# A change to a kernel

A Trainium2 kernel in raw Bass. Each change is traced through the code before it is run; then its result is given, and at the end why.

## The kernel

This version passes the check below. Parts that the changes do not touch are left out, as marked.

~~~python
from contextlib import ExitStack
import concourse.bass as bass
from concourse import mybir
F32 = mybir.dt.float32
F32R = mybir.dt.float32r
BF16 = mybir.dt.bfloat16
U8 = mybir.dt.uint8
U32 = mybir.dt.uint32
ALU = mybir.AluOpType
ACT = mybir.ActivationFunctionType
AX_X = mybir.AxisListType.X
P = 128
BIG = float(2 ** 100)
EPS = 1e-5
def xattn_moe_kernel(nc, x, ctx_in, attn_mask, key_mask, Wq, bq, Wk, bk, Wv, bv, Wo, bo,
                     router_w, router_b, expert_w, expert_b, out):
    B, T, D = x.shape
    S = ctx_in.shape[1]
    E = router_w.shape[1]
    H = 16
    DK = D // H
    SCALE = 1.0 / float(DK) ** 0.5
    KC = D // P
    TH = T // P
    HC = H // KC
    G = 4
    NF = H // 2
    NM = TH * H // G
    NT = B * TH
    SB = B - 2
    NS = SB * TH
    NB = NS + E - 1
    EP = E // 2
    NU = TH * EP
    HR = 8
    es = ExitStack()
    scr_h = nc.dram_tensor("sorted_h", [NB * P, D], F32).ap()
    scr_y = nc.dram_tensor("sorted_y", [NB * P, D], F32).ap()
    with es:
        def sb(name, shape, dt=F32):
            return es.enter_context(nc.sbuf_tensor(name, shape, dt))
        def sem(name):
            return es.enter_context(nc.semaphore(name))
# ... lines 44 to 66 left out
        XR = B
# ... lines 68 to 91 left out
        PR = 4
# ... lines 93 to 146 left out
        ps = [es.enter_context(nc.psum_tensor(f"ps{i}", [P, 512], F32)) for i in range(8)]
        TR, PJ, OV = ps[0], ps[1], ps[7]
        MX = [ps[2], ps[3]]
        ST = [ps[4], ps[5]]
        RT = ps[6]
# ... lines 152 to 155 left out
        WB = [MX[0], MX[1], ST[0], ST[1]]
        S_ = {}
        def s(name):
            if name not in S_:
                S_[name] = sem(name)
            return S_[name]
        for n in ("d_w d_e d_bias d_z d_c0 d_c1 d_k0 d_k1 d_out d_sc "
                  "c_pool c_dve p_w p_dn v_dn a_T a_tb a_dT a_w v_w g_eH g_e "
                  "g_r1 g_r2 p_xT p_q p_cT p_k p_v p_st p_pv p_mx p_T p_ot p_on p_op p_hT p_lg p_lt p_dT p_bs p_y "
                  "a_xH a_qH a_cH a_kH a_kb a_exp a_onH a_hH a_lg a_le "
                  "v_ve1 v_xn v_xL v_qL v_cL v_kL v_kbL v_va v_tb v_mx v_ov v_on v_rd v_onL v_x1 v_ve2 v_hn v_hL v_lc v_lg v_dsp v_acc v_y "
                  "a_ov g_xbo v_cum v_rk a_r v_r p_rk v_be v_idx p_bT a_bH v_bL p_by a_y v_fin "
                  "dve").split() + [f"d_x{b}" for b in range(B)] + [f"d_hb{i}" for i in range(HR)] + [f"d_gy{i}" for i in range(NS)] + [f"d_ys{i}" for i in range(HR)]:
            s(n)
        block = es.enter_context(nc.Block())
        ITER = range(-2, B + 2)
        MAXIMA = [[0, 1], [2], [3], [4], [5], [6], [7], []]
        def hidden_buf(b):
            return (xH, xL) if b == B - 1 else (hH, hL)
        UB = [OV, ST[0], ST[1]] + [OV] * (NU - 3) + [(OV, PJ, TR)[n % 3] for n in range(NU)]
        def unit(u):
            b, n = SB + u // NU, u % NU
            return b, n // TH, n % TH, UB[u]
        TURN = [MX[0][:, 0:D], MX[1][:, 0:D]]
        PROD = [ST[0][:, 0:D], ST[1][:, 0:D]]
        @block.sync
        def _(sp):
            def load(b):
                sp.dma_start(xr[:, b, :, :], x[b].rearrange("(h p) d -> p h d", p=P)).then_inc(s(f"d_x{b}"), 16)
                if b >= 2:
                    sp.wait_ge(s("p_cT"), b - 1)
                sp.dma_start(ctxs[:, b % 2, :], ctx_in[b]).then_inc(s(f"d_c{b % 2}"), 16)
                if b >= 2:
                    sp.wait_ge(s("v_tb"), b - 1)
                sp.dma_start(kp8[:, b % 2, :], key_mask[b].partition_broadcast(P)).then_inc(s(f"d_k{b % 2}"), 16)
            load(0)
            for i, w in enumerate((Wq, Wk, Wv, Wo)):
                sp.dma_start(w_nat[:, i, :, :], w.rearrange("(k p) d -> p k d", p=P)).then_inc(s("d_w"), 16)
            sp.dma_start(bq_c[:, :], bq.rearrange("(m p) -> p m", p=P), allow_slow_non_contiguous=True).then_inc(s("d_bias"), 16)
            sp.dma_start(bk_c[:, :], bk.rearrange("(m p) -> p m", p=P), allow_slow_non_contiguous=True).then_inc(s("d_bias"), 16)
            sp.dma_start(am8[:, :, :], attn_mask.rearrange("(h p) s -> p h s", p=P)).then_inc(s("d_bias"), 16)
            sp.dma_start(bo_b[:, :], bo.partition_broadcast(P)).then_inc(s("d_bias"), 16)
            sp.dma_start(bv_b[:, :], bv.partition_broadcast(P)).then_inc(s("d_bias"), 16)
            sp.dma_start(rb_b[:, :], router_b.partition_broadcast(P)).then_inc(s("d_bias"), 16)
            sp.dma_start(eb[:, :], expert_b).then_inc(s("d_bias"), 16)
            sp.dma_start(r_nat[:, :, :], router_w.rearrange("(k p) e -> p k e", p=P)).then_inc(s("d_bias"), 16)
            load(1)
            sp.dma_start(e_nat[:, :, :], expert_w.rearrange("e (k p) d -> k p e d", p=P)[0]).then_inc(s("d_e"), 16)
            sp.wait_ge(s("c_dve"), 3)
            sp.dma_start(scr_h.rearrange("(p n) d -> p n d", p=P),
                         zer[:, :].unsqueeze(1).to_broadcast([P, NB, D])).then_inc(s("d_z"), 16)
            load(2)
            load(3)
            sp.wait_ge(s("g_e"), EP)
            sp.dma_start(e_nat[:, :, :], expert_w.rearrange("e (k p) d -> k p e d", p=P)[1]).then_inc(s("d_e"), 16)
            for b in range(4, B):
                load(b)
            def load_block(j):
                if j >= HR:
                    sp.wait_ge(s("p_bT"), j - HR + 1)
                sp.dma_start(hb[:, j % HR, :], scr_h[j * P:(j + 1) * P, :]).then_inc(s(f"d_hb{j % HR}"), 16)
            def store_block(j):
                sp.wait_ge(s("a_y"), j + 1)
                sp.dma_start(scr_y[j * P:(j + 1) * P, :], yb[:, j % HR, :]).then_inc(s(f"d_ys{j % HR}"), 16)
            sp.wait_ge(s("g_e"), KC * EP)
            sp.wait_ge(s("d_sc"), 16 * NS)
            for j in range(HR):
                load_block(j)
            for j in range(NB):
                if j + HR < NB:
                    load_block(j + HR)
                store_block(j)
            for t in list(range(NS, NT)) + list(range(NS)):
                if t < NS:
                    sp.wait_ge(s("v_fin"), t + 1)
                else:
                    sp.wait_ge(s("v_dn"), (t // TH - SB) * NU + (EP - 1) * TH + t % TH + 1)
                sp.dma_start(out[t // TH, (t % TH) * P:(t % TH + 1) * P, :], xr[:, t // TH, t % TH, :]).then_inc(s("d_out"), 16)
            sp.wait_ge(s("d_out"), 16 * NT)
        @block.gpsimd
        def _(pool):
            c = s("c_pool")
            pool.memset(identf[:, :], 0.0).then_inc(c, 1)
            pool.memset(identb[:, :], 0.0).then_inc(c, 1)
            pool.memset(sel[:, :, :], 0.0).then_inc(c, 1)
            pool.memset(ind[:, :], 1.0).then_inc(c, 1)
            pool.memset(mhalf[:, :], -0.5).then_inc(c, 1)
            pool.iota(iota8[:, :], pattern=[[1, E]], base=0, channel_multiplier=0,
                      allow_small_or_imprecise_dtypes=True).then_inc(c, 1)
            pool.memset(utri[:, :], 1.0).then_inc(c, 1)
            pool.memset(tri8[:, :, :], 1.0).then_inc(c, 1)
            pool.memset(onesb[:, :], 1.0).then_inc(c, 1)
            pool.iota(j128[:, :], pattern=[[P, NS]], base=0, channel_multiplier=0,
                      allow_small_or_imprecise_dtypes=True).then_inc(c, 1)
            pool.iota(jblk[:, :], pattern=[[1, NB]], base=0, channel_multiplier=0,
                      allow_small_or_imprecise_dtypes=True).then_inc(c, 1)
            pool.wait_ge(c, 11)
            for m in (identf, identb):
                pool.affine_select(out=m[:, :], in_=m[:, :], compare_op=ALU.not_equal, fill=1.0,
                                   base=0, pattern=[[-1, P]], channel_multiplier=1).then_inc(c, 1)
            pool.affine_select(out=sel[:, :, :], in_=sel[:, :, :], compare_op=ALU.not_equal, fill=1.0,
                               base=0, pattern=[[0, HC], [-1, S]], channel_multiplier=1).then_inc(c, 1)
            pool.affine_select(out=ind[:, :], in_=ind[:, :], compare_op=ALU.is_ge, fill=0.0,
                               base=0, pattern=[[-DK, HC]], channel_multiplier=1).then_inc(c, 1)
            pool.wait_ge(c, 15)
            pool.affine_select(out=sel[:, :, :], in_=sel[:, :, :], compare_op=ALU.not_equal, fill=1.0,
                               base=-S, pattern=[[-1, HC], [0, S]], channel_multiplier=1).then_inc(c, 1)
            pool.affine_select(out=ind[:, :], in_=ind[:, :], compare_op=ALU.is_ge, fill=0.0,
                               base=DK - 1, pattern=[[DK, HC]], channel_multiplier=-1).then_inc(c, 1)
            pool.affine_select(out=utri[:, :], in_=utri[:, :], compare_op=ALU.is_gt, fill=0.0,
                               base=0, pattern=[[1, P]], channel_multiplier=-1).then_inc(c, 1)
            pool.affine_select(out=tri8[:, :, :], in_=tri8[:, :, :], compare_op=ALU.is_gt, fill=0.0,
                               base=0, pattern=[[1, E], [-1, E]], channel_multiplier=0).then_inc(c, 1)
            def rsqrt1(b):
                pool.wait_ge(s("v_ve1"), b + 1)
                if b >= 1:
                    pool.wait_ge(s("v_xn"), b)
                pool.tensor_tensor(rs1[:, :], ve1[:, :], mhalf[:, :], ALU.pow).then_inc(s("g_r1"), 1)
            def add_bo(b):
                pool.wait_ge(s("v_xn"), b + 1)
                pool.tensor_tensor(xr[:, b, :, :], xr[:, b, :, :], bo_b[:, :].unsqueeze(1).to_broadcast([P, TH, D]),
                                   ALU.add).then_inc(s("g_xbo"), 1)
            def rsqrt2(b):
                pool.wait_ge(s("v_ve2"), b + 1)
                if b >= 1:
                    pool.wait_ge(s("v_hn"), b)
                pool.tensor_tensor(rs2[:, :], ve2[:, :], mhalf[:, :], ALU.pow).then_inc(s("g_r2"), 1)
            def scatter():
                pool.wait_ge(s("v_idx"), 1)
                pool.wait_ge(s("d_z"), 16)
                for t in range(NS):
                    pool.indirect_dma_start(scr_h, bass.IndirectOffsetOnAxis(ap=slot[:, t:t + 1], axis=0),
                                            hn[:, t, :], None).then_inc(s("d_sc"), 16)
            def gather():
                for i in range(HR):
                    pool.wait_ge(s(f"d_ys{i}"), 16 * len([j for j in range(NB) if j % HR == i]))
                for t in range(NS):
                    pool.indirect_dma_start(gy[:, t, :], None, scr_y,
                                            bass.IndirectOffsetOnAxis(ap=slot[:, t:t + 1], axis=0)).then_inc(s(f"d_gy{t}"), 16)
            def split_experts(n):
                k, e0 = n // EP, 2 * (n % EP)
                pool.wait_ge(s("d_e"), 16 * (k + 1))
                pool.tensor_copy(eH[:, k, e0:e0 + 2, :], e_nat[:, e0:e0 + 2, :]).then_inc(s("g_eH"), 1)
                pool.wait_ge(s("g_eH"), n + 1)
                pool.tensor_tensor(eL[:, k, e0:e0 + 2, :], e_nat[:, e0:e0 + 2, :],
                                   eH[:, k, e0:e0 + 2, :].bitcast(F32), ALU.subtract).then_inc(s("g_e"), 1)
            rsqrt1(0)
            pool.wait_ge(s("d_bias"), 16 * 8)
            add_bo(0)
            for i in ITER:
                if 0 < i + 2 < B:
                    rsqrt1(i + 2)
                    add_bo(i + 2)
                for n in {-2: [0, 1], -1: [2, 3], 1: [4], 2: [5], 3: [6], 4: [7]}.get(i, []):
                    split_experts(n)
                if 0 <= i - 1 < B:
                    rsqrt2(i - 1)
                if i - 2 == SB - 1:
                    scatter()
            gather()
        DENSE = {B: [[], [0], [1], [2], [], [3], [4], [5]],
                 B + 1: [[6], [7], [8], [9], [10], [11], [12], [13]]}
        SUMS = {B: [[], [], [], [], [], [0, 1, 2, 3], [4], [5]],
                B + 1: [[6], [7], [], [], [8, 9], [10, 11], [12], [13]]}
        STEPS = {B: [[], [], [], [], [], [0, 1, 2], [3, 4, 5], [6, 7, 8]],
                 B + 1: [[9, 10, 11], [12, 13, 14], [15, 16,17], [18, 19], [], [], [], []]}
        def at(table, i, f):
            return table[i][f] if i in table else []
        def left(table, n):
            return range(max(sum(table[B + 1], [])) + 1, n)
        RTb = RT[:, 0:KC * T // 2].bitcast(BF16).rearrange("p (c t) -> p c t", c=KC)
        @block.tensor
        def _(pe):
            pe.wait_ge(s("c_pool"), 19)
            for i in range(4):
                pe.wait_ge(s("d_w"), 64)
                for kin in range(KC):
                    for ko in range(KC):
                        t = pe.transpose(WB[i][:, kin * D + ko * P:kin * D + (ko + 1) * P],
                                         w_nat[:, i, ko, kin * P:(kin + 1) * P], identf[:, :])
                t.then_inc(s("p_w"), 1)
            def three(out_ap, l, r):
                n = 0
                for k in range(KC):
                    for a, c in ((l[0], r[0]), (l[0], r[1]), (l[1], r[0])):
                        n += 1
                        t = pe.matmul(out_ap, a(k), c(k), start=(n == 1), stop=(n == 3 * KC))
                return t
            def turn4(src):
                for k in range(KC):
                    for h in range(TH):
                        t = pe.transpose(TRk[:, k, h * P:(h + 1) * P], src(h, k), identf[:, :])
                return t
            def a_ctx_turn(b):
                pe.wait_ge(s(f"d_c{b % 2}"), 16 * (b // 2 + 1))
                for k in range(KC):
                    t = pe.transpose(TR[:, k * S:(k + 1) * S], ctxs[:, b % 2, k * P:(k + 1) * P], identf[0:S, 0:S])
                t.then_inc(s("p_cT"), 1)
            def a_keys(b):
                pe.wait_ge(s("v_cL"), b + 1)
                for m in range(KC):
                    t = three(PJ[:, m * S:(m + 1) * S],
                              (lambda k: wH[:, 1, k, m * P:(m + 1) * P], lambda k: wL[:, 1, k, m * P:(m + 1) * P]),
                              (lambda k: cH[:, k, :], lambda k: cL[:, k, :]))
                t.then_inc(s("p_k"), 1)
            def a_values(b):
                t = three(TR[0:S, 0:D], (lambda k: cH[:, k, :], lambda k: cL[:, k, :]),
                          (lambda k: wH[:, 2, k, :], lambda k: wL[:, 2, k, :]))
                t.then_inc(s("p_v"), 1)
            def a_x_turn(b):
                pe.wait_ge(s("v_xn"), b + 1)
                turn4(lambda h, k: xn[:, h, k * P:(k + 1) * P]).then_inc(s("p_xT"), 1)
            def a_queries(b):
                pe.wait_ge(s("v_xL"), b + 1)
                for m in range(KC):
                    t = three(PJk[:, m, :],
                              (lambda k: wH[:, 0, k, m * P:(m + 1) * P], lambda k: wL[:, 0, k, m * P:(m + 1) * P]),
                              (lambda k: xH[:, k, :], lambda k: xL[:, k, :]))
                t.then_inc(s("p_q"), 1)
            def mx(b, i):
                h, c, q = i // 4, (i // 2) % 2, i % 2
                if i == 0:
                    pe.wait_ge(s("a_kb"), b + 1)
                    pe.wait_ge(s("v_tb"), b + 1)
                    pe.wait_ge(s("a_qH"), KC * (b + 1))
                n = NM * b + i
                if n >= 2:
                    pe.wait_ge(s("v_mx"), n - 1)
                o = MX[i % 2][:, 0:G * S]
                hd = c * HC + q * G
                pe.matmul(o, qH[:, b % 3, c, h * P:(h + 1) * P], kbH[:, b % 3, hd:hd + G, :], start=True, stop=False)
                pe.matmul(o, identb[:, :], tb[:, b % 2, h, 0, 0:S].unsqueeze(1).to_broadcast([P, G, S]),
                          start=False, stop=True).then_inc(s("p_mx"), 1)
            def turn_bias(b):
                pe.wait_ge(s("v_mx"), NM * (b + 1))
                pe.wait_ge(s("a_tb"), b + 1)
                for c in range(KC):
                    for h in range(TH):
                        t = pe.transpose(RTb[:, c, h * P:(h + 1) * P], tb[:, b % 2, h, c, :], identb[:, :])
                t.then_inc(s("p_T"), 1)
            def st(b, f):
                n = NF * b + f
                if f == 0:
                    pe.wait_ge(s("a_T"), b + 1)
                    pe.wait_ge(s("v_kbL"), b + 1)
                    pe.wait_ge(s("v_qL"), b + 1)
                if n >= 2:
                    pe.wait_ge(s("a_exp"), n - 1)
                for j in range(2):
                    hd = 2 * f + j
                    c = hd // HC
                    o = ST[f % 2][0:S, j * T:(j + 1) * T]
                    pe.matmul(o, kbH[:, b % 3, hd, :], qH[:, b % 3, c, :], start=True, stop=False)
                    pe.matmul(o, kbL[:, b % 2, hd, :], qH[:, b % 3, c, :], start=False, stop=False)
                    pe.matmul(o, kbH[:, b % 3, hd, :], qL[:, b % 3, c, :], start=False, stop=False)
                    t = pe.matmul(o, sel[:, hd % HC, :], tT[:, b % 2, c, :], start=False, stop=True)
                t.then_inc(s("p_st"), 1)
            def pv(b, g):
                pe.wait_ge(s("a_exp"), NF * b + 2 * g + 2)
                pe.wait_ge(s("v_va"), b + 1)
                if g % 2 == 0 and (b or g):
                    pe.wait_ge(s("a_ov"), 2 * b + g // 2)
                for j in range(G):
                    hd = G * g + j
                    t = pe.matmul(OVg[32 * j:32 * j + 32, g % 2, :], va[:, b % 3, hd, :, :],
                                  pr[:, (hd // 2) % PR, hd % 2, :], start=True, stop=True)
                t.then_inc(s("p_pv"), 1)
            def c_out_turn(b):
                pe.wait_ge(s("a_ov"), 2 * b + 2)
                for h, bank in enumerate((TR, PJ)):
                    if h == 0:
                        read("v_va", b + 3)
                        read("v_hL", b - 1)
                    else:
                        read("v_kL", b + 3)
                    for g in range(H // G):
                        t = pe.transpose(bank[:, g * P:(g + 1) * P], ou[:, g, h * P:(h + 1) * P], identf[:, :])
                    t.then_inc(s("p_ot"), 1)
            def c_norm_turn(b):
                pe.wait_ge(s("v_on"), TH * (b + 1))
                turn4(lambda h, k: on[:, h, k * P:(k + 1) * P]).then_inc(s("p_on"), 1)
            def c_project(b):
                pe.wait_ge(s("v_onL"), b + 1)
                for h in range(TH):
                    t = three(PJk[:, h, :],
                              (lambda k: oH[:, k, h * P:(h + 1) * P], lambda k: oL[:, k, h * P:(h + 1) * P]),
                              (lambda k: wH[:, 3, k, :], lambda k: wL[:, 3, k, :]))
                t.then_inc(s("p_op"), 1)
            def c_hidden_turn(b):
                pe.wait_ge(s("v_hn"), b + 1)
                turn4(lambda h, k: hn[:, TH * b + h, k * P:(k + 1) * P]).then_inc(s("p_hT"), 1)
            def c_logits(b):
                pe.wait_ge(s("v_hL"), b + 1)
                hi, lo = hidden_buf(b)
                t = three(RT[0:E, 0:T], (lambda k: rH[:, k, :], lambda k: rL[:, k, :]),
                          (lambda k: hi[:, k, :], lambda k: lo[:, k, :]))
                t.then_inc(s("p_lg"), 1)
            def r_turn(b):
                pe.wait_ge(s("a_lg"), b + 1)
                for h in range(TH):
                    t = pe.transpose(RT[:, h * E:(h + 1) * E], lgT[:, h * P:(h + 1) * P], identf[0:E, 0:E])
                t.then_inc(s("p_lt"), 1)
            def r_gates_turn(b):
                pe.wait_ge(s("v_dsp"), b + 1)
                for h in range(TH):
                    t = pe.transpose(RT[0:E, h * P:(h + 1) * P], dsp[:, b % 2, h, :], identf[:, :])
                t.then_inc(s("p_dT"), 1)
            def r_bias(b):
                for h in range(TH):
                    t = pe.matmul(RTk[:, h, :], dT[:, h * P:(h + 1) * P], eb[:, :], start=True, stop=True)
                t.then_inc(s("p_bs"), 1)
            def r_ranks():
                n = NS * E
                pe.matmul(RT[:, 0:n], utri[:, :], oh[:, 0:NS, :], start=True, stop=False)
                pe.matmul(RT[:, 0:n], onesb[:, :], cum[:, 0:NS, :], start=False, stop=True)
                pe.matmul(RT[:, n:n + E], onesb[:, :], cum[:, NS, :], start=True, stop=True).then_inc(s("p_rk"), 1)
            experts = {}
            def load_experts(js):
                for j in js:
                    if j == 0:
                        pe.wait_ge(s("v_be"), 1)
                    if j < NB:
                        experts[j] = pe.value_load(be[0:1, j:j + 1], min_val=0, max_val=E - 1)
            def block_step(j):
# ... lines 480 to 517 left out
            def read(name, b, per=1):
                if 0 <= b < B:
                    pe.wait_ge(s(name), per * (b + 1))
            a_ctx_turn(0)
            for i in ITER:
                A, M, C, R = i + 2, i + 1, i - 1, i - 2
                isA, isM, isS, isC, isR = (0 <= n < B for n in (A, M, i, C, R))
                for f in range(NF):
                    if isS and f:
                        st(i, f)
                    if f == 6 and i + 3 < B:
                        read("v_onL", C)
                        read("v_xL", A)
                        a_ctx_turn(i + 3)
                    if isM:
                        for n in MAXIMA[f]:
                            mx(M, n)
                    if f == 3 and isA:
                        read("v_va", A)
                        if isC:
                            pe.wait_ge(s("v_on"), TH * C + 1)
                        a_x_turn(A)
                    if f == 0:
                        if isC:
                            pv(C, 3)
                        if isA:
                            read("v_x1", R)
                            read("v_qL", M)
# ... lines 546 to 550 left out
                    if f == 1:
                        if isA:
                            read("v_hL", R)
                            a_values(A)
                        if isR:
                            read("a_T", i)
                            read("v_acc", R - 1)
# ... lines 558 to 560 left out
                    if f == 2:
                        if isC:
                            c_out_turn(C)
                        if isR:
                            r_turn(R)
                    if f == 3 and isS:
                        pv(i, 0)
                    if f == 4:
                        if isC:
                            read("v_xL", A)
                            c_norm_turn(C)
                        if isA:
                            read("v_kL", A)
                            a_queries(A)
                    if f == 5:
# ... lines 576 to 580 left out
                        if R == SB - 1:
                            pe.wait_ge(s("v_dsp"), R + 1)
                            r_ranks()
                            pe.wait_ge(s("v_rk"), 1)
                        if isR:
                            r_gates_turn(R)
                    if f == 6:
                        if isR:
                            pe.wait_ge(s("a_dT"), R + 1)
                            r_bias(R)
# ... lines 591 to 609 left out
        def _(act):
# ... lines 611 to 627 left out
            def exp(b, f):
                n = NF * b + f
                act.wait_ge(s("p_st"), n + 1)
                if n >= PR:
                    act.wait_ge(s("p_pv"), (n - PR) // 2 + 1)
                act.activation(pr[:, f % PR, :, :], ST[f % 2][0:S, :], ACT.Exp, scale=SCALE).then_inc(s("a_exp"), 1)
            def out_copy(b, half):
                act.wait_ge(s("p_pv"), 4 * b + 2 * half + 2)
                if b >= 1:
                    act.wait_ge(s("p_ot"), TH * b)
                act.activation(ou[:, 2 * half:2 * half + 2, :], OVg, ACT.Copy).then_inc(s("a_ov"), 1)
            def ctx_high(b):
                act.wait_ge(s("p_cT"), b + 1)
                if b >= 1:
                    act.wait_ge(s("p_v"), b)
                act.activation(cH[:, :, :], TR[:, 0:KC * S], ACT.Copy).then_inc(s("a_cH"), 1)
            def keys_high(b):
                act.wait_ge(s("p_k"), b + 1)
                if b >= 1:
                    act.wait_ge(s("v_kL"), b)
                    act.wait_ge(s("a_kb"), b)
                for m in range(KC):
                    act.activation(kH[:, m, :], PJ[:, m * S:(m + 1) * S], ACT.Identity,
                                   bias=bk_c[:, m:m + 1]).then_inc(s("a_kH"), 1)
            def keys_masked(b, n0, n1):
                if n0 == 0:
                    act.wait_ge(s("a_kH"), KC * (b + 1))
                    if b >= 3:
                        act.wait_ge(s("p_st"), NF * (b - 2))
                for h in range(n0, n1):
                    a = act.activation(kbH[:, b % 3, h, :], kH[:, h // HC, :].bitcast(F32), ACT.Copy,
                                       scale=ind[:, h % HC:h % HC + 1])
                if n1 == H:
                    a.then_inc(s("a_kb"), 1)
            def x_high(b):
                act.wait_ge(s("p_xT"), b + 1)
                if b >= 1:
                    act.wait_ge(s("p_q"), b)
                act.activation(xH[:, :, :], TR[:, :], ACT.Copy).then_inc(s("a_xH"), 1)
            def queries_high(b):
                act.wait_ge(s("p_q"), b + 1)
                for m in range(KC):
                    act.activation(qH[:, b % 3, m, :], PJk[:, m, :], ACT.Identity,
                                   bias=bq_c[:, m:m + 1]).then_inc(s("a_qH"), 1)
            def gate_exp(b):
                act.wait_ge(s("v_lc"), b + 1)
                act.activation(le[:, :, :], lc[:, :, :], ACT.Exp).then_inc(s("a_le"), 1)
            def norm_high(b):
                act.wait_ge(s("p_on"), b + 1)
                if b >= 1:
                    act.wait_ge(s("p_op"), b)
                act.activation(oH[:, :, :], TR[:, :], ACT.Copy).then_inc(s("a_onH"), 1)
            def hidden_high(b):
                act.wait_ge(s("p_hT"), b + 1)
                if b >= 1:
                    act.wait_ge(s("p_lg"), b)
                act.activation(hidden_buf(b)[0][:, :, :], TR[:, :], ACT.Copy).then_inc(s("a_hH"), 1)
            def bias_copy(b):
                act.wait_ge(s("p_T"), b + 1)
                if b >= 2:
                    act.wait_ge(s("p_st"), NF * (b - 1))
                act.activation(tT[:, b % 2, :, :], RTb, ACT.Copy).then_inc(s("a_T"), 1)
            def bias_double(b):
                act.wait_ge(s("v_tb"), b + 1)
                act.activation(tb[:, b % 2, :, 1, 0:S], tb[:, b % 2, :, 0, 0:S], ACT.Copy).then_inc(s("a_tb"), 1)
            def gates_copy(b):
                act.wait_ge(s("p_dT"), b + 1)
                act.activation(dT[:, :], RT[0:E, 0:T], ACT.Copy).then_inc(s("a_dT"), 1)
            def logits_copy(b):
                act.wait_ge(s("p_lg"), b + 1)
                act.activation(lgT[:, :], RT[0:E, 0:T], ACT.Copy).then_inc(s("a_lg"), 1)
# ... lines 699 to 701 left out
            EARLY = [0, 0, 6, 10, 13, H, H, H, H]
            MASKED = [0, 0, 3, 6, 9, 12, 15, H, H]
            for i in ITER:
                A, M, C, R = i + 2, i + 1, i - 1, i - 2
                isA, isM, isS, isC, isR = (0 <= n < B for n in (A, M, i, C, R))
                for f in range(NF):
                    if f == 0:
                        if isC:
                            out_copy(C, 1)
                        if isA:
                            keys_high(A)
                    if isS:
                        exp(i, f)
                    if f == 1 and isR:
                        logits_copy(R)
                    if f == 2 and isM:
                        bias_double(M)
                    if f == 3 and isA:
                        x_high(A)
                    if f == 4:
                        if isR:
                            gate_exp(R)
                        if isC:
                            norm_high(C)
                        if isA:
                            queries_high(A)
                    if f == 5:
                        if isS:
                            out_copy(i, 0)
                        if isR:
                            gates_copy(R)
                    if f == 6 and i + 3 < B:
                        ctx_high(i + 3)
                    if f == 7:
# ... lines 736 to 739 left out
                    masked = EARLY if i < 0 else MASKED
                    if isA and masked[f + 1] > masked[f]:
                        keys_masked(A, masked[f], masked[f + 1])
                    for j in at(STEPS, i, f):
# ... lines 744 to 749 left out
        def _(v):
            cnt = [0]
            def link(ins):
                cnt[0] += 1
                ins.then_inc(s("dve"), 1)
                v.wait_ge(s("dve"), cnt[0])
# ... lines 756 to 759 left out
            def ln_stats(src, stt, mvt, vet, name):
                for h in range(TH):
                    i = v.bn_stats(stt[:, h, :], src(h))
                link(i)
                for h in range(TH):
                    i = v.bn_aggr(mvt[:, h, :], stt[:, h, :])
                link(i)
                v.tensor_scalar(vet[:, :], mvt[:, :, 1], EPS, None, ALU.add).then_inc(s(name), 1)
            def ln1_stats(b):
                v.wait_ge(s(f"d_x{b}"), 16)
                if b >= 1:
                    v.wait_ge(s("g_r1"), b)
                ln_stats(lambda h: xr[:, b, h, :], st1, mv1, ve1, "v_ve1")
            def ln1_apply(b):
                v.wait_ge(s("g_r1"), b + 1)
                if b >= 1:
                    v.wait_ge(s("p_xT"), b)
                for h in range(TH):
                    i = v.tensor_scalar(xn[:, h, :], xr[:, b, h, :], mv1[:, h, 0:1], rs1[:, h:h + 1],
                                        ALU.subtract, ALU.mult)
                i.then_inc(s("v_xn"), 1)
            def ctx_low(bn):
                v.wait_ge(s("a_cH"), bn + 1)
                v.tensor_tensor(cL[:, :, :], TR[:, 0:KC * S].rearrange("p (k s) -> p k s", k=KC),
                                cH[:, :, :].bitcast(F32), ALU.subtract).then_inc(s("v_cL"), 1)
# ... lines 785 to 797 left out
            def keys_low(bn):
                v.wait_ge(s("v_kL"), bn + 1)
                if bn >= 2:
                    v.wait_ge(s("p_st"), NF * (bn - 1))
                for m in range(KC):
                    i = v.tensor_tensor(kbL[:, bn % 2, m * HC:(m + 1) * HC, :],
                                        kL[:, bn % 2, m, :].unsqueeze(1).to_broadcast([P, HC, S]),
                                        ind[:, :].unsqueeze(2).to_broadcast([P, HC, S]), ALU.mult)
                i.then_inc(s("v_kbL"), 1)
            def mask_bias(bn):
                pn = bn % 2
                v.wait_ge(s(f"d_k{pn}"), 16 * (bn // 2 + 1))
                if bn >= 2:
                    v.wait_ge(s("p_T"), bn - 1)
                v.scalar_tensor_tensor(out=tb[:, pn, :, 0, 0:S],
                                       in0=kp8[:, pn, :].unsqueeze(1).to_broadcast([P, TH, S]),
                                       scalar=-BIG, in1=attnb[:, :, :], op0=ALU.mult, op1=ALU.add).then_inc(s("v_tb"), 1)
            def empty_rows(b):
                v.wait_ge(s("v_mx"), NM * (b + 1))
                link(v.tensor_scalar(mg[:, :], tb[:, b % 2, :, 0, S], BIG / 2, None, ALU.is_lt))
                link(v.reciprocal(mr[:, :], mg[:, :]))
                link(v.tensor_tensor(nanf[:, b % 2, :], mg[:, :], mr[:, :], ALU.mult))
            def x_low(bn):
                v.wait_ge(s("a_xH"), bn + 1)
                v.tensor_tensor(xL[:, :, :], TRk, xH[:, :, :].bitcast(F32), ALU.subtract).then_inc(s("v_xL"), 1)
            def queries_low(bn):
                pn = bn % 3
                v.wait_ge(s("a_qH"), KC * (bn + 1))
                if bn >= 3:
                    v.wait_ge(s("p_st"), NF * (bn - 2))
                for m in range(KC):
                    i = v.scalar_tensor_tensor(out=qL[:, pn, m, :], in0=PJk[:, m, :], scalar=bq_c[:, m:m + 1],
                                               in1=qH[:, pn, m, :].bitcast(F32), op0=ALU.add, op1=ALU.subtract)
                i.then_inc(s("v_qL"), 1)
            def route_logits(b):
                v.wait_ge(s("p_lt"), b + 1)
                link(v.tensor_tensor(lg[:, :, :], RT[:, 0:TH * E].rearrange("p (h e) -> p h e", h=TH),
                                     rb_b[:, :].unsqueeze(1).to_broadcast([P, TH, E]), ALU.add))
                for h in range(TH):
                    i = v.max(mx8[:, h, :], lg[:, h, :])
                link(i)
                v.tensor_tensor(lc[:, :, :], lg[:, :, :], mx8[:, :, 0:1].to_broadcast([P, TH, E]),
                                ALU.subtract).then_inc(s("v_lc"), 1)
                for h in range(TH):
                    i = v.max_index(ix8[:, h, :], mx8[:, h, :], lg[:, h, :])
                link(i)
                link(v.tensor_copy(ixf[:, :], ix8[:, :, 0]))
            def route_choice(b):
                for h in range(TH):
                    i = v.tensor_scalar(oh[:, TH * b + h, :], iota8[:, :], ixf[:, h:h + 1], None, ALU.is_equal)
                link(i)
                if b < SB:
                    for h in range(TH):
                        t = TH * b + h
                        link(v.tensor_tensor(cum[:, t + 1, :], cum[:, t, :], oh[:, t, :], ALU.add))
                v.wait_ge(s("a_le"), b + 1)
                link(v.tensor_reduce(sm[:, :], le[:, :, :], AX_X, ALU.add))
                link(v.reciprocal(gts[:, TH * b:TH * b + TH], sm[:, :]))
                for h in range(TH):
                    i = v.tensor_scalar(dsp[:, b % 2, h, :], oh[:, TH * b + h, :], gts[:, TH * b + h:TH * b + h + 1], None, ALU.mult)
                i.then_inc(s("v_dsp"), 1)
            def add_bias(b):
                v.wait_ge(s("p_bs"), b + 1)
                v.tensor_tensor(xr[:, b, :, :], xr[:, b, :, :], RTk, ALU.add).then_inc(s("v_acc"), 1)
            def ranks_copy():
                v.wait_ge(s("p_rk"), 1)
                v.tensor_copy(tot[:, :], RT[:, NS * E:NS * E + E])
                v.tensor_copy(rk[:, :, :], RT[:, 0:NS * E].rearrange("p (t e) -> p t e", t=NS)).then_inc(s("v_rk"), 1)
            def places():
                v.wait_ge(s("v_rk"), 1)
                link(v.tensor_tensor(cmpn[:, :, :], tot[:, :].unsqueeze(2).to_broadcast([P, E, NS]),
                                     j128[:, :].unsqueeze(1).to_broadcast([P, E, NS]), ALU.is_gt))
                link(v.tensor_reduce(nblk[:, :], cmpn[:, :, :], AX_X, ALU.add))
                link(v.tensor_tensor(trin[:, :, :], tri8[:, :, :], nblk[:, :].unsqueeze(1).to_broadcast([P, E, E]), ALU.mult))
                link(v.tensor_reduce(sbk[:, :], trin[:, :, :], AX_X, ALU.add))
                v.tensor_scalar(base[:, :], sbk[:, :], float(P), None, ALU.mult)
                link(v.tensor_tensor(endb[:, :], sbk[:, :], nblk[:, :], ALU.add))
                link(v.tensor_tensor(rk2[:, :, :], rk[:, :, :], base[:, :].unsqueeze(1).to_broadcast([P, NS, E]), ALU.add))
                link(v.tensor_tensor(rk[:, :, :], rk2[:, :, :], oh[:, 0:NS, :], ALU.mult))
                link(v.tensor_reduce(slotf[:, :], rk[:, :, :], AX_X, ALU.add))
                v.tensor_copy(slot[:, :], slotf[:, :]).then_inc(s("v_idx"), 1)
                link(v.tensor_tensor(cmpb[:, :, :], endb[:, :].unsqueeze(1).to_broadcast([P, NB, E]),
                                     jblk[:, :].unsqueeze(2).to_broadcast([P, NB, E]), ALU.is_le))
                link(v.tensor_reduce(bef[:, :], cmpb[:, :, :], AX_X, ALU.add))
                v.tensor_scalar(be[:, :], bef[:, :], float(E - 1), None, ALU.min).then_inc(s("v_be"), 1)
            def maxima(b, i):
                h, c, q = i // 4, (i // 2) % 2, i % 2
                v.wait_ge(s("p_mx"), NM * b + i + 1)
                v.tensor_reduce(tb[:, b % 2, h, c, S + q * G:S + (q + 1) * G],
                                MX[i % 2][:, 0:G * S].rearrange("p (g s) -> p g s", g=G),
                                AX_X, ALU.max, negate=True).then_inc(s("v_mx"), 1)
            def normalise(b):
                if b >= 1:
                    v.wait_ge(s("p_on"), b)
                o4 = [bank[:, :].rearrange("p (n z d) -> p n z d", n=H, z=2) for bank in (TR, PJ)]
                for h in range(TH):
                    v.wait_ge(s("p_ot"), TH * b + h + 1)
                    i = v.reciprocal(rd[:, h, :], o4[h][:, :, 1, 0])
                link(i)
                for h in range(TH):
                    i = v.tensor_scalar(rdn[:, h, :], rd[:, h, :], nanf[:, b % 2, h:h + 1], None, ALU.mult)
                link(i)
                for h in range(TH):
                    v.tensor_tensor(on[:, h, :].rearrange("p (n d) -> p n d", n=H), o4[h][:, :, 0, :],
                                    rdn[:, h, :].unsqueeze(2).to_broadcast([P, H, DK]),
                                    ALU.mult).then_inc(s("v_on"), 1)
            def norm_low(b):
                v.wait_ge(s("a_onH"), b + 1)
                v.tensor_tensor(oL[:, :, :], TRk, oH[:, :, :].bitcast(F32), ALU.subtract).then_inc(s("v_onL"), 1)
            def residual(b):
                v.wait_ge(s("p_op"), b + 1)
                v.wait_ge(s("g_xbo"), b + 1)
                v.tensor_tensor(xr[:, b, :, :], xr[:, b, :, :], PJk, ALU.add).then_inc(s("v_x1"), 1)
                v.wait_ge(s("v_x1"), b + 1)
                if b >= 1:
                    v.wait_ge(s("g_r2"), b)
                ln_stats(lambda h: xr[:, b, h, :], st2, mv2, ve2, "v_ve2")
            def hidden(b):
                v.wait_ge(s("g_r2"), b + 1)
                for h in range(TH):
                    ins = v.tensor_scalar(hn[:, TH * b + h, :], xr[:, b, h, :], mv2[:, h, 0:1], rs2[:, h:h + 1],
                                          ALU.subtract, ALU.mult)
                ins.then_inc(s("v_hn"), 1)
            def hidden_low(b):
                v.wait_ge(s("a_hH"), b + 1)
                hi, lo = hidden_buf(b)
                v.tensor_tensor(lo[:, :, :], TRk, hi[:, :, :].bitcast(F32), ALU.subtract).then_inc(s("v_hL"), 1)
            def block_part(j):
                if j < NB:
                    v.wait_ge(s("a_bH"), j + 1)
                    v.tensor_tensor(bL[:, j % 2, :, :], TURN[j % 2].rearrange("p (k t) -> p k t", k=KC),
                                    bH[:, j % 2, :, :].bitcast(F32), ALU.subtract).then_inc(s("v_bL"), 1)
            def dense_part(u):
                b, p, h, bank = unit(u)
                v.wait_ge(s("v_dsp"), b + 1)
                v.wait_ge(s("p_dn"), u + 1)
                for e in range(2):
                    i = v.scalar_tensor_tensor(out=xr[:, b, h, :], in0=bank[:, e * D:(e + 1) * D],
                                               scalar=dsp[:, b % 2, h, 2 * p + e:2 * p + e + 1],
                                               in1=xr[:, b, h, :], op0=ALU.mult, op1=ALU.add)
                    if e == 0:
                        link(i)
                i.then_inc(s("v_dn"), 1)
                v.wait_ge(s("v_dn"), u + 1)
            def finish(t):
                v.wait_ge(s(f"d_gy{t}"), 16)
                b, h = t // TH, t % TH
                v.scalar_tensor_tensor(out=xr[:, b, h, :], in0=gy[:, t, :], scalar=gts[:, t:t + 1],
                                       in1=xr[:, b, h, :], op0=ALU.mult, op1=ALU.add).then_inc(s("v_fin"), 1)
            ln1_stats(0)
            for i in range(4):
                v.wait_ge(s("a_w"), i + 1)
                v.tensor_tensor(wL[:, i, :, :], WB[i][:, :].rearrange("p (k d) -> p k d", k=KC),
                                wH[:, i, :, :].bitcast(F32), ALU.subtract).then_inc(s("v_w"), 1)
                if i == 0:
                    ln1_apply(0)
            v.wait_ge(s("d_bias"), 16 * 8)
            link(v.tensor_scalar(attnb[:, :, :], am8[:, :, :], -BIG, None, ALU.mult))
            ctx_low(0)
            for i in ITER:
                A, M, C, R = i + 2, i + 1, i - 1, i - 2
                isA, isM, isS, isC, isR = (0 <= n < B for n in (A, M, i, C, R))
                for f in range(NF):
                    if f == 0 and isR:
                        hidden_low(R)
                    if f == 5 and isA:
                        queries_low(A)
                    if f == 6 and isC:
                        residual(C)
                    if f == 6 and R == SB - 1:
                        places()
                    if isM:
                        for n in MAXIMA[f]:
                            maxima(M, n)
                    if f == 0 and isM:
                        keys_low(M)
                    if f == 1 and isA:
                        keys_values(A)
                        if A:
                            ln1_stats(A)
                    if f == 2:
                        if A and isA:
                            ln1_apply(A)
                        if isC:
                            normalise(C)
                    if f == 3:
                        if isA:
                            x_low(A)
                        if isR:
                            route_logits(R)
                    if f == 4:
                        if isC:
                            norm_low(C)
                        if isR:
                            route_choice(R)
                    if f == (5 if i >= 0 else 2) and isA:
                        mask_bias(A)
                    if f == 5 and R == SB - 1:
                        ranks_copy()
                    if f == 7:
                        if isR:
                            add_bias(R)
                            v.wait_ge(s("v_acc"), R + 1)
                        if i + 3 < B:
                            ctx_low(i + 3)
                        if isC:
                            hidden(C)
                        if isM:
                            empty_rows(M)
                    for u in at(SUMS, i, f):
                        dense_part(u)
                    for j in at(STEPS, i, f):
                        block_part(j)
                if i == -1:
                    v.wait_ge(s("a_r"), 1)
                    v.tensor_tensor(rL[:, :, :], r_nat[:, :, :], rH[:, :, :].bitcast(F32), ALU.subtract).then_inc(s("v_r"), 1)
            for j in left(STEPS, NB + 1):
                block_part(j)
            for u in left(SUMS, 2 * NU):
                dense_part(u)
            for t in range(NS):
                finish(t)
_INS = ['x', 'ctx_1024', 'mask_SxS2_bk1', 'mask_BxS2_bf0', 'L0_xattn_Wq', 'L0_xattn_bq', 'L0_xattn_Wk',
        'L0_xattn_bk', 'L0_xattn_Wv', 'L0_xattn_bv', 'L0_xattn_Wo', 'L0_xattn_bo', 'L0_ffn_router_w',
        'L0_ffn_router_b', 'L0_ffn_expert_w', 'L0_ffn_expert_b']
_OUTS = [((8, 256, 256), 'float32')]
def kernel(**inputs):
    import numpy as _np
    import concourse.bacc as _bacc
    from concourse import mybir as _mybir
    from concourse.bass_utils import run_bass_kernel_spmd as _run
    nc = _bacc.Bacc("TRN2", target_bir_lowering=False, num_devices=1)
    arrays, args = {}, []
    for name in _INS:
        a = _np.ascontiguousarray(inputs[name])
        arrays[f"in_{name}_dram"] = a
        args.append(nc.dram_tensor(f"in_{name}_dram", a.shape, _mybir.dt.from_np(a.dtype), kind="ExternalInput").ap())
    for i, (shape, dtype) in enumerate(_OUTS):
        dt = _mybir.dt.from_np(_np.dtype(dtype))
        args.append(nc.dram_tensor(f"out_{i}_dram", shape, dt, kind="ExternalOutput").ap())
    xattn_moe_kernel(nc, *args)
    r = _run(nc, [arrays], core_ids=[0])
    return r.results[0]["out_0_dram"]
~~~

## The check

Each version is built for the chip and then run in the instruction-level simulator with its race detector on. The run must end, and the outputs must be finite and agree with the reference within bounds. A version can fail by a data race, a semaphore race, a deadlock, NaN or inf, wrong values, a read of memory that it has not written, or a refusal by the build. The simulator fills memory that was never written with NaN and refuses most reads of bytes that still belong to an earlier tile.

## Change 1, to the kernel above

~~~diff
--- before.py
+++ after.py
@@ -960,8 +960,11 @@
                 for f in range(NF):
                     if f == 0 and isR:
                         hidden_low(R)
-                    if f == 5 and isA:
-                        queries_low(A)
+                    if f == 5:
+                        if isA:
+                            queries_low(A)
+                        if isR:
+                            route_choice(R)
                     if f == 6 and isC:
                         residual(C)
                     if f == 6 and R == SB - 1:
@@ -988,8 +991,6 @@
                     if f == 4:
                         if isC:
                             norm_low(C)
-                        if isR:
-                            route_choice(R)
                     if f == (5 if i >= 0 else 2) and isA:
                         mask_bias(A)
                     if f == 5 and R == SB - 1:
~~~

### Trace

1. The diff, hunk by hunk.
 - Hunk 1: the vector loop's `f == 5` head becomes `queries_low(A)` if `isA`, then `route_choice(R)` if `isR`. It touches oh, cum, sm, gts, dsp, le, ixf, iota8 and the semaphores a_le, v_dsp, dve.
 - Hunk 2: `route_choice(R)` is removed after `norm_low(C)` in `f == 4`. No operand, shape, tag or count changes; only the place in the vector queue moves.

2. Constants. The output is (8, 256, 256), so B=8, T=256, D=256, TH=2, KC=2, SB=6. E is not printed directly. The sync queue waits `g_e >= KC * EP`, and the pool issues splits n=0..7, one g_e each, so 2·EP must not exceed 8. The table `{-2: [0, 1], ... 4: [7]}` with `k = n // EP` over two k halves gives EP=4, E=8. Then NU = TH·EP = 8, which fits SUMS: it lists 0..13, and `left(SUMS, 2 * NU)` supplies 14 and 15.

3. Producers for the moved function. Its body waits `a_le >= b+1`; `gate_exp(R)` stands first in scalar f=4 and needs v_lc, which `route_logits(R)` raises at vector f=3. `queries_low(A)`, now ahead of it, needs a_qH, which comes from scalar f=4 after p_q of tensor f=4. Does tensor f=4 need v_dsp? `c_norm_turn` and `a_queries` wait for v_on, v_xL and v_kL only. No cycle shows here; lines 576-580 are left out.

4. Operands of the moved body. ixf is written through `link(v.tensor_copy(ixf[:, :], ix8[:, :, 0]))` at f=3, so it is complete. oh is linked before cum reads it, and sm before the reciprocal. le is next overwritten by `gate_exp(R+1)`, which needs v_lc from the following trip's `route_logits`, queued after this body; the body's reduction is closed by its own `link`. These orders close with semaphores, not queue position.

5. Readers of v_dsp on the tensor queue. `r_gates_turn(R)` waits `v_dsp >= R+1` at f=5, and `r_ranks()` at R=5 waits v_dsp >= 6. Vector `ranks_copy()` waits p_rk in the same f=5, after `route_choice(5)`. For R=5 the sequence is choice (v_dsp=6), r_ranks (p_rk=1), ranks_copy. That holds. `mx(M, 5)` ahead of these needs only earlier maxima.

6. Readers of v_dsp on the vector queue itself: `dense_part(u)` waits `v.wait_ge(s("v_dsp"), b + 1)`, with b from `SB + u // NU`. Is the increment always queued before this wait?
 - i=8, R=6: SUMS[8] is `[[], [], [], [], [], [0, 1, 2, 3], [4], [5]]`. u=0..3 come at the end of f=5, with b=6, needing v_dsp >= 7. `route_choice(6)` stands at the head of the same f=5, so v_dsp is 7. Closed.
 - i=9, R=7: f=0 has u=6 and f=1 has u=7, both b=6, threshold 7. Closed.
 - i=9, f=4: SUMS[9][4] is `[8, 9]`. u=8 gives b = 6 + 8//8 = 7, threshold 8.

7. Value of v_dsp at i=9, f=4. The only increment is `i.then_inc(s("v_dsp"), 1)` at the end of `route_choice`. Calls so far on the vector queue are b=0..6, one per trip i=2..8, so the value is 7. `route_choice(7)` now sits at the head of f=5 of i=9, behind `for u in at(SUMS, i, f): dense_part(u)` of f=4. Before the change it ran earlier in f=4, ahead of that loop. The vector queue therefore waits for 8 while the instruction that makes it 8 is behind the wait on the same queue. The PSUM and VectorE pages aside, the Trainium skill's statement that each engine has its own instruction stream and that VectorE's queue is strict FIFO (the tensor engine page) leaves no way past it.

8. Could anything else release it? No other engine increments v_dsp in the printed code. The tensor queue stops at `r_gates_turn(7)`, which also wants 8. The sync queue's output stores want v_dn up to 16, which needs these dense parts, so the block cannot end.

9. Remaining places. PSUM: `route_choice` reads no bank, so no bank ownership changes. dsp[b % 2] for b=7 writes slot 1, last used by b=5, whose `r_gates_turn(5)` is covered by the a_dT, p_bs and v_acc chain at the end of trip 7. The left-out `dense_unit` and `block_step` do not bear on step 7.

10. Ranking. The self-wait in step 7 is certain on every schedule; no race, bad value or illegal operand precedes it. The forecast is that the run gets to trip i=9, f=4, and stops on the vector queue with v_dsp at 7 and 8 wanted.

Verdict before the run: it deadlocks (chance of passing: 2 in 100).

### Result

The version deadlocked.

~~~text
DeadlockException: Deadlock detected!
simulate(): machine quiescent with 30 timeline(s) still parked — deadlock:
  core 0 I-180: parked on SemWait { wait: SyncWait { sync_type: semaphore, id: 114, ant_name: Some("v_dn"), wait_mode: sem_ge_imm, wait_value: Some(15), wait_reg: None }, receive_overhead_ns: 0 }
  core 0 I-3088: parked on SemWait { wait: SyncWait { sync_type: semaphore, id: 172, ant_name: Some("v_dsp"), wait_mode: sem_ge_imm, wait_value: Some(8), wait_reg: None }, receive_overhead_ns: 29 }
  core 0 I-3863: parked on SemWait { wait: SyncWait { sync_type: semaphore, id: 139, ant_name: Some("p_dT"), wait_mode: sem_ge_imm, wait_value: Some(8), wait_reg: None }, receive_overhead_ns: 8 }
  core 0 I-4890: parked on SemWait { wait: SyncWait { sync_type: semaphore, id: 172, ant_name: Some("v_dsp"), wait_mode: sem_ge_imm, wait_value: Some(8), wait_reg: None }, receive_overhead_ns: 11 }
[cut]
~~~

## Trying a fix

Step 7 found it: of the two printed waits for `v_dsp` at 8, one is `dense_part(8)`, queued before `route_choice(7)`. The sync queue's `v_dn` 15 and `p_dT` 8 follow; the message is cut. Units 8 and 9 must move behind the choice, within trip 9's `f == 5`.

~~~diff
--- before.py
+++ after.py
@@ -317,5 +317,5 @@
                  B + 1: [[6], [7], [8], [9], [10], [11], [12], [13]]}
         SUMS = {B: [[], [], [], [], [], [0, 1, 2, 3], [4], [5]],
-                B + 1: [[6], [7], [], [], [8, 9], [10, 11], [12], [13]]}
+                B + 1: [[6], [7], [], [], [], [8, 9, 10, 11], [12], [13]]}
         STEPS = {B: [[], [], [], [], [], [0, 1, 2], [3, 4, 5], [6, 7, 8]],
                  B + 1: [[9, 10, 11], [12, 13, 14], [15, 16,17], [18, 19], [], [], [], []]}
~~~

`route_choice(7)` now precedes units 8 to 11, still in ascending order. The new risk is a bank released later: by `UB`, unit 10 takes `TR`, while unit 11 needs `OV` back from unit 8. Tensor likely issues unit 11 in `f == 5`, and the choice needs only earlier tensor work, so no cycle appears. The left-out `dense_unit` waits keep a small doubt; the change's moved call stays. Chance of passing: 93 in 100.

The patched version passed the check.

The run confirms that the printed cycle is gone and no second fault shows; it was not run on a chip. The patch cures it and gives up the f=4 place of units 8 and 9, so trip 9's vector order is again that of the first kernel. "must move [...] within trip 9's `f == 5`" is too narrow: printed lines allow f=6 if units 10 and 11 move there too, since the units must stay in ascending order; the left-out `dense_unit` was not checked for it. Tensor's unit 11 in f=5 was a guess at left-out lines.

## Why change 1 failed

In the code, an increment must stand in its queue ahead of every wait on that queue that counts it; the skill's strict-FIFO VectorE queue leaves no way round. Before the change, `route_choice(7)` stood in f=4 ahead of the loop over `SUMS`, which protected u=8 and 9. A chip would hang too, since the wait and the increment stand on VectorE's one strict-FIFO queue; not run.

The trace in hindsight. The forecast was right, and step 7 decided it. Steps 3, 4 and 5 have slips that do not touch the verdict. In step 3, `exp(i, f)` stands ahead of `gate_exp(R)` in scalar f=4 while `isS` holds. In step 4, the order for le also rests on queue position, since `route_logits(R+1)` raises v_lc from behind this body. In step 5, R=5 means i=7 and M=8, so `isM` is false and no `mx` runs in that trip. Step 9 set the left-out `dense_unit` and `block_step` aside; the patched version passed with them unchanged. The trace named no second fault.

To carry over. When a call that raises a semaphore moves later in an engine's loop, check every wait for it on the same queue that it may now stand behind, the entries of schedule tables included. Check those entries at each batch boundary, here u=8 where b steps from 6 to 7. A wait on another queue matters too, if this queue must pass a signal from behind that wait before it reaches the call.
